# A change to a kernel

A Trainium2 kernel in Tile. Each change is traced through the code before it is run; then its result is given, and at the end why.

## The kernel

This version passes the check below. Parts that the changes do not touch are left out, as marked.

~~~python
import math
from contextlib import ExitStack
import numpy as np
import concourse.bass as bass
import concourse.tile as tile
from concourse import mybir
from concourse._compat import with_exitstack
F32 = mybir.dt.float32
I32 = mybir.dt.int32
SP = mybir.EngineType.SP
SYNC = mybir.DependencyInfo(mybir.DependencyClass.Sync, mybir.DependencyReason.DATA)
AF = mybir.ActivationFunctionType
ALU = mybir.AluOpType
AX = mybir.AxisListType
PSUM = bass.MemoryType.PSUM
P = 128
S, T, C = 16, 256, 128
H, D = 16, 8
BS = 64
NE, HID = 8, 512
NHC = HID // P
NQ = T // BS
NG = S // 2
TQ = NG * P
CH = 512
NTOK = NQ * TQ
TOP = 2
TT = 256
LISTED = 2
def full(n):
    return (TOP * n * TQ - (NE - 1) * TT) // TT
ALL = (TOP * NTOK + (NE - 1) * TT) // TT
LISTS = [full(LISTED)] + [full(n) - full(n - 1) for n in range(LISTED + 1, NQ)]
LISTS.append(ALL - sum(LISTS))
KMAX = max(LISTS)
READY = [sum(LISTS[:-1]) + NE - 1] * LISTED
READY += [(TOP * n * TQ + NE * (TT - 1)) // TT for n in range(LISTED + 1, NQ + 1)]
NJ = NTOK // TT
RW = 132
EPS = 1e-5
SCALE = float(np.float32(1.0 / math.sqrt(D)))
RW_SCALE = 0.5 / math.sqrt(12)
NEG = -1e30
K_ID, K_HM, K_PM, K_M4, K_BIAS, K_DESC = 0, 128, 132, 148, 164, 196
K_ONE, K_TRI, K_STEP, K_LOW, K_NUM = 204, 332, 460, 476, 540
K_DEST = K_NUM + KMAX
K_PAD = K_DEST + TOP * NQ * NG
K_ROW = K_PAD + 2 * KMAX
K_FIRST = K_ROW + 2
K_END = K_FIRST + NE
B_Q, B_K, B_TOR, B_IQ, B_IK, B_IV = range(6)
def _constants():
    p = np.arange(P)[:, None]
    h = np.arange(H)[None, :]
    c = np.zeros((P, K_END), np.float32)
    c[:, K_ID : K_ID + P] = np.eye(P)
    c[:, K_HM : K_HM + 4] = (p // D) % 4 == np.arange(4)[None, :]
    c[:, K_PM : K_PM + H] = p // 64 == h % 2
    c[:, K_M4 : K_M4 + H] = p // 32 == h % 4
    eye = np.eye(S)
    band = eye + np.roll(eye, 1, axis=1) + np.roll(eye, -1, axis=1)
    pair = np.full((32, 32), NEG)
    pair[:S, :S] = band
    pair[S:, S:] = band
    c[:, K_BIAS : K_BIAS + 32] = np.tile(pair, (4, 1))
    c[:, K_DESC : K_DESC + NE] = NE - np.arange(NE)
    c[:, K_ONE : K_ONE + P] = 1.0
    c[:, K_TRI : K_TRI + P] = (p < np.arange(P)[None, :]) - 1.0
    c[:, K_STEP : K_STEP + NJ] = TT * np.arange(NJ)
    c[:, K_LOW : K_LOW + NE * NE] = np.tril(np.ones((NE, NE))).reshape(1, -1)
    c[:, K_NUM : K_NUM + KMAX] = TT * np.arange(KMAX)
    place = np.arange(NQ * NG)[None, :, None] * P + p[:, :, None]
    c[:, K_DEST : K_DEST + TOP * NQ * NG] = (TOP * place + np.arange(TOP)).reshape(P, -1)
    pad = TOP * NTOK + TT * np.arange(KMAX)[None, :, None] + 2 * p[:, :, None] + np.arange(2)
    c[:, K_PAD : K_PAD + 2 * KMAX] = pad.reshape(P, 2 * KMAX)
    c[:, K_ROW : K_ROW + 2] = 2 * p + np.arange(2)
    c[:, K_FIRST : K_FIRST + NE] = NTOK * np.arange(NE)
    return c
@with_exitstack
# ... lines 80 to 98 left out
):
    nc = tc.nc
    const = ctx.enter_context(tc.tile_pool(name="const", bufs=1))
    p1 = ctx.enter_context(tc.tile_pool(name="p1", bufs=1))
    p2 = ctx.enter_context(tc.tile_pool(name="p2", bufs=2))
    p6 = ctx.enter_context(tc.tile_pool(name="p6", bufs=6))
    p3 = ctx.enter_context(tc.tile_pool(name="p3", bufs=3))
    dram = ctx.enter_context(tc.tile_pool(name="dram", bufs=1, space=bass.MemoryType.DRAM))
    ps_gu = ctx.enter_context(tc.tile_pool(name="ps_gu", bufs=3, space=PSUM))
    ps_acc = ctx.enter_context(tc.tile_pool(name="ps_acc", bufs=1, space=PSUM))
    ps_sc = ctx.enter_context(tc.tile_pool(name="ps_sc", bufs=2, space=PSUM))
    ps_mm = ctx.enter_context(tc.tile_pool(name="ps_mm", bufs=2, space=PSUM))
    xq = [const.tile([P, NG, C], F32, name=f"xq{q}") for q in range(NQ)]
    def load_x(q, gs):
        return [
            nc.sync.dma_start(
                out=xq[q][s2 * BS : (s2 + 1) * BS, gs],
                in_=x.rearrange("(g s) t c -> s t g c", s=2)[s2, q * BS : (q + 1) * BS, gs],
            )
            for s2 in range(2)
        ]
    def load(name, src, shape, engine):
        t = const.tile(shape, F32, name=name)
        late.append(engine.dma_start(out=t, in_=src))
        return t
    late = []
# ... lines 125 to 141 left out
    ob_bc = load("ob_bc", out_b.partition_broadcast(P), [P, C], nc.sync)
    def const_of(at, n):
        return k_late[:, at - K_DESC : at - K_DESC + n]
    ident = k_sb[:, K_ID : K_ID + P]
# ... lines 146 to 148 left out
    minus_half = const.tile([P, NG], F32, name="minus_half")
    nc.gpsimd.memset(minus_half, -0.5)
    def value_tiles(name, n, mask):
        tiles = [const.tile([P, n, H, D + 1], F32, name=f"{name}{i}") for i in range(2)]
        for t in tiles:
            for j in range(n):
                nc.gpsimd.tensor_copy(t[:, j, :, D], mask)
        return tiles
# ... lines 157 to 160 left out
    ones = const_of(K_ONE, P)
    tri = const_of(K_TRI, P)
    step = const_of(K_STEP, NJ)
    low = const_of(K_LOW, NE * NE).rearrange("p (a b) -> p a b", b=NE)
    pads = const_of(K_PAD, 2 * KMAX).rearrange("p (i b) -> p i b", b=2)
    in_tile = const_of(K_ROW, 2)
    number = const_of(K_NUM, KMAX)
    first_row = const_of(K_FIRST, NE)
    no_pads = const.tile([P, 2], F32, name="no_pads")
    nc.gpsimd.memset(no_pads, 0.0)
    none_done = const.tile([P, NE], F32, name="none_done")
    nc.gpsimd.memset(none_done, 0.0)
    rows = [const.tile([P, NG, TOP, RW], F32, name=f"rows{i}") for i in range(2)]
    for t in rows:
        nc.gpsimd.memset(t[:, :, :, C + 1 : RW], 0.0)
    runs = [const.tile([P, NG + NG, NE], F32, name=f"runs{i}") for i in range(2)]
    for t in runs:
        nc.gpsimd.memset(t[:, 0:NG], 0.0)
    sorted_in = [dram.tile([NE * NTOK, RW], F32, name=f"sorted_in{i}") for i in range(2)]
    results = [dram.tile([TOP * NTOK + KMAX * TT, C], F32, name=f"results{i}") for i in range(2)]
    zero = const.tile([P, TT // P * RW], F32, name="zero")
    nc.gpsimd.memset(zero, 0.0)
    def fill(layer):
        put = nc.sync.dma_start(
            out=sorted_in[layer]
            .rearrange("(e n) r -> e (n r)", e=NE)[:, 0 : TT * RW]
            .rearrange("e (p r) -> p e r", p=P),
            in_=zero.unsqueeze(1).to_broadcast([P, NE, TT // P * RW]),
        )
        before[layer] = [put.ins]
        late.append(put)
    before, after, puts = {}, {}, {}
    for layer in range(2):
        fill(layer)
    def follow(ins, others):
        for other in others:
            tc.add_manual_dep(ins, other.name, SYNC, reason="rows by places read at run time")
    beat, att_last = [None], [None]
    arrived = [None]
    def behind_now(put):
        if beat[0] is not None:
            follow(put.ins, beat)
        return put
    def psum(name):
        return ps_mm.tile([P, 512], F32, tag="mm", name=name)
    def layernorm_t(q, halves, name, put, keep=None, own=None):
        mv = p2.tile([P, NG, 2], F32, tag="mv", name=f"mv_{name}")
        rstd = p2.tile([P, NG], F32, tag="rstd", name=f"rs_{name}")
        ln = {}
        for half in halves:
            stats = p2.tile([P, 4, 6], F32, tag="stats", name=f"st_{name}_{half}")
# ... lines 212 to 218 left out
            veps = p2.tile([P, 4], F32, tag="veps", name=f"ve_{name}_{half}")
# ... lines 220 to 222 left out
        for half in halves:
            if keep is None:
                ln[half] = p2.tile([P, 4, C], F32, tag="ln", name=f"ln_{name}_{half}")
# ... lines 226 to 239 left out
        for half in halves:
# ... lines 241 to 248 left out
            yield
    def add_row(q, half, row):
        xs = xq[q][:, 4 * half : 4 * half + 4]
        nc.gpsimd.tensor_tensor(xs, xs, row.unsqueeze(1).to_broadcast([P, 4, C]), ALU.add)
    q_scale = const.tile([P, 4], F32, name="q_scale")
# ... lines 254 to 259 left out
    for col in (B_Q, B_IQ):
        q_bias[col] = const.tile([P, 4], F32, name=f"q_bias{col}")
        nc.vector.tensor_scalar(q_bias[col], q_scale, b_sb[:, col : col + 1], None, ALU.mult)
    def queries(qT, src, w, col, name):
        pq = psum(f"q_{name}")
        nc.tensor.matmul(pq, lhsT=w, rhs=src, start=True, stop=True)
        for r in range(4):
            nc.scalar.activation(
                qT[:, :, r, :], pq.rearrange("p (a k) -> p a k", k=qT.shape[3]),
                AF.Identity, bias=q_bias[col][:, r : r + 1], scale=q_scale[:, r : r + 1],
            )
    def keys(kx, src, w, col, name):
        pk = psum(f"k_{name}")
        nc.tensor.matmul(pk, lhsT=w, rhs=src, start=True, stop=True)
        kT = p2.tile([P, CH], F32, tag="kT", name=f"kT_{name}")
        nc.scalar.activation(kT, pk, AF.Identity, bias=b_sb[:, col : col + 1])
        yield
        for j in range(4):
            behind_now(nc.vector.tensor_scalar(kx[:, j, :], kT, head_masks[j], None, ALU.mult))
    def spread(t, pt, n):
        k = P // n
        return (
            t, pt.rearrange("p (a k) -> p a k", k=k).unsqueeze(2).to_broadcast([P, CH // k, n, k])
        )
    def values(vt, src, g, n, w, name):
        pv = psum(f"v_{name}")
        for a in range(n):
# ... lines 287 to 298 left out
    def divided(o, name):
        o = o.rearrange("p (h d) -> p h d", d=D + 1)
        rec = p2.tile([P, H], F32, tag="rec", name=f"rec_{name}")
        nc.vector.reciprocal(rec, o[:, :, D])
        att = p2.tile([P, H, D], F32, tag="att", name=f"att_{name}")
        att_last[0] = nc.vector.tensor_tensor(
            att, o[:, :, 0:D], rec.unsqueeze(2).to_broadcast([P, H, D]), ALU.mult
        ).ins
        return att.rearrange("p h d -> p (h d)")
    ready = {}
    def prepare_a(q, half):
        n = f"A{q}_{half}"
        lnT = p2.tile([P, CH // BS, 2, BS], F32, tag="src", name=f"lnT_{n}")
        qT = p2.tile([P, CH // BS, 4, BS], F32, tag="qT", name=f"q_{n}")
        kx = p2.tile([P, 4, CH], F32, tag="kx", name=f"k_{n}")
        def put(_, pt):
            nc.scalar.copy(*spread(lnT, pt, 2))
        yield from layernorm_t(q, [half], n, put, own=lambda half: add_row(q, half, bv_bc))
        yield from keys(kx, lnT[:, :, 0], wk_sb, B_K, n)
        queries(qT, lnT[:, :, 0], wq_sb, B_Q, n)
        ready[q, half] = lnT, qT, kx
        yield
    def attention_a(q, half):
        lnT, qT, kx = ready.pop((q, half))
        for g in range(4 * half, 4 * half + 4):
# ... lines 324 to 327 left out
            ex = p2.tile([P, 2, 8, BS], F32, tag="ex", name=f"ex_{n}")
            for b in range(2):
                sc = ps_sc.tile([P, 512], F32, tag="sc", name=f"sc_{n}_{b}")
# ... lines 331 to 339 left out
                mx = p3.tile([P, 16], F32, tag="mx", name=f"mx_{n}_{b}")
# ... lines 341 to 347 left out
            eT = p2.tile([P, 2, 4, P], F32, tag="eT", name=f"eT_{n}")
# ... lines 349 to 371 left out
    def normal_b(q):
        lnT = p1.tile([P, BS, S], F32, tag="lnT", name=f"lnB_{q}")
        def put(half, pt):
            nc.scalar.copy(
                lnT.rearrange("c t s -> c s t")[:, 8 * half : 8 * half + 8, :],
                pt.rearrange("c (s t) -> c s t", t=BS),
            )
        yield from layernorm_t(
            q, range(2), f"B{q}", put, own=lambda half: add_row(q, half, ob_bc)
        )
        ready[q] = lnT.rearrange("c t s -> c (t s)")
    def prepare_b(q, half):
        n = f"B{q}_{half}"
        xt = p2.tile([P, CH // 32, 4, 32], F32, tag="src", name=f"xt_{n}")
        qT = p2.tile([P, CH // 32, 4, 32], F32, tag="qT", name=f"q_{n}")
        kx = p2.tile([P, 4, CH], F32, tag="kx", name=f"k_{n}")
        px = psum(f"xt_{n}")
        nc.tensor.matmul(
            px, lhsT=wt_sb, rhs=ready[q][:, half * CH : (half + 1) * CH], start=True, stop=True
        )
        nc.scalar.activation(
            *spread(xt, px, 4), AF.Identity, bias=b_sb[:, B_TOR : B_TOR + 1]
        )
        yield
        yield from keys(kx, xt[:, :, 0], wi_sb[:, P : 2 * P], B_IK, n)
        queries(qT, xt[:, :, 0], wi_sb[:, 0:P], B_IQ, n)
        ready[q, half] = xt, qT, kx
        yield
    outs = {}
    def attention_b(q, half):
        xt, qT, kx = ready.pop((q, half))
        if half == 0:
            outs[q] = p1.tile([P, S, BS], F32, tag="oT", name=f"oT_{q}")
        oT = outs[q]
        def turn(g, att):
            pot = psum(f"ot_B{q}_{g}")
            nc.tensor.transpose(pot[:, 0:P], att, ident)
            nc.scalar.activation(
                oT.rearrange("c s t -> c t s")[:, 8 * g : 8 * g + 8, :],
                pot[:, 0:P].rearrange("c (t s) -> c t s", s=S),
                AF.Identity, bias=b_sb[:, B_IV : B_IV + 1],
            )
        pending = None
        for dg in range(2 * half, 2 * half + 2):
# ... lines 416 to 419 left out
            ex = p2.tile([P, 2, H, 32], F32, tag="ex", name=f"ex_B{q}_{dg}")
            for gg in range(2):
                g = 2 * dg + gg
                n = f"B{q}_{dg}_{gg}"
                sc = ps_sc.tile([P, 512], F32, tag="sc", name=f"sc_{n}")
# ... lines 425 to 432 left out
                sb = p2.tile([P, H, 32], F32, tag="sb", name=f"sb_{n}")
# ... lines 434 to 438 left out
                mx = p3.tile([P, 16], F32, tag="mx", name=f"mx_{n}")
# ... lines 440 to 445 left out
            for gg in range(2):
# ... lines 447 to 455 left out
                eT = p2.tile([P, 2, 4, P], F32, tag="eT", name=f"eT_{n}")
# ... lines 457 to 476 left out
    def finish_b(q):
        oT = outs.pop(q)
        for half in range(2):
            py = psum(f"y_B{q}_{half}")
            for i in range(4):
                s0 = 2 * (4 * half + i)
                nc.tensor.matmul(
                    py[:, i * P : (i + 1) * P],
                    lhsT=oT[:, s0 : s0 + 2, :].rearrange("c s t -> c (s t)"),
                    rhs=wo_sb, start=True, stop=True,
                )
            xs = xq[q][:, 4 * half : 4 * half + 4, :].rearrange("p g c -> p (g c)")
            nc.vector.tensor_tensor(xs, py, xs, ALU.add)
    tables, ends, dones = {}, {}, {}
    def router(layer, q):
        n = f"F{layer}_{q}"
        row = rows[q % 2]
        pl = psum(f"lg_{n}")
        lnT = p1.tile([P, TQ], F32, tag="lnF", name=f"ln_{n}")
        def put(half, pt):
            nc.scalar.copy(lnT[:, half * CH : (half + 1) * CH], pt)
        def keep(g):
            return row[:, g, 0, 0:C]
# ... lines 500 to 506 left out
        at = K_DEST + q * TOP * NG
# ... lines 508 to 512 left out
        lg = p1.tile([P, NG, NE], F32, tag="lg", name=f"lgs_{n}")
        behind_now(nc.vector.tensor_copy(lg.rearrange("p g e -> p (g e)"), pl[:, 0 : NG * NE]))
        def wide(t):
            return t.unsqueeze(2).to_broadcast([P, NG, NE])
        hots = p1.tile([P, TOP, NG, NE], F32, tag="hots", name=f"hots_{n}")
        def largest(values, i):
            top = p1.tile([P, NG], F32, tag=f"top{i}", name=f"top{i}_{n}")
            nc.vector.tensor_reduce(top, values, AX.X, ALU.max)
            hot = hots[:, i]
            nc.vector.tensor_tensor(hot, values, wide(top), ALU.is_equal)
            nc.vector.tensor_tensor(
                hot, hot, desc.unsqueeze(1).to_broadcast([P, NG, NE]), ALU.mult
            )
            first = p1.tile([P, NG], F32, tag=f"first{i}", name=f"first{i}_{n}")
            nc.vector.tensor_reduce(first, hot, AX.X, ALU.max)
            nc.vector.tensor_tensor(hot, hot, wide(first), ALU.is_equal)
            return top, hot
        v1, hot1 = largest(lg, 0)
        rest = p1.tile([P, NG, NE], F32, tag="rest", name=f"rest_{n}")
# ... lines 532 to 534 left out
        ratio = p1.tile([P, NG], F32, tag="ratio", name=f"ratio_{n}")
        behind_now(nc.vector.tensor_tensor(ratio, v2, v1, ALU.subtract))
        nc.scalar.activation(ratio, ratio, AF.Exp)
        first, last = runs
        nc.vector.tensor_tensor(first[:, NG:], hot1, hot2, ALU.add)
        taken = p1.tile([P, NG, NE], F32, tag="taken", name=f"taken_{n}")
# ... lines 541 to 548 left out
        w1 = p1.tile([P, NG], F32, tag="w1", name=f"w1_{n}")
# ... lines 550 to 568 left out
        ends[layer, q] = p2.tile([P, NE], F32, tag=f"end{q}", name=f"end_{n}")
        behind_now(nc.vector.tensor_tensor(ends[layer, q], start, pn[:, 0:NE], ALU.add))
        place = p1.tile([P, NG, NE], F32, tag="place", name=f"place_{n}")
# ... lines 572 to 578 left out
        pos = p1.tile([P, TOP, NG], F32, tag="pos", name=f"pos_{n}")
        nc.vector.tensor_reduce(pos, hots, AX.X, ALU.add)
        pos_i = p2.tile([P, TOP, NG], I32, tag="pos_i", name=f"pos_i_{n}")
# ... lines 582 to 599 left out
    def tile_tables(layer, li):
        K, last = LISTS[li], li == len(LISTS) - 1
        C, V = li + 1, (li + 1) * NE
        end = ends[layer, LISTED - 1 + li]
        def small(name, shape, dtype=F32):
            return p1.tile(shape, dtype, tag=f"tab_{name}", name=f"{name}_{layer}_{li}")
        def by_tile(name):
            t = small(name, [P, KMAX * (len(LISTS) * NE - 1)])
            return t[:, 0 : K * (V - 1)].rearrange("p (k v) -> p k v", v=V - 1)
        def each(t):
            return t.unsqueeze(1).to_broadcast([P, C, NE])
        bound = small("bound", [P, 1 + len(LISTS), NE])
        upper = bound[:, 1 : 1 + C]
        done = none_done if li == 0 else dones[layer, li - 1]
        count = small("count", [P, len(LISTS) + 1, NE])
# ... lines 615 to 619 left out
        if not last:
            n = C + 1
            nc.vector.tensor_scalar(count[:, C], count[:, C - 1], float(1 - TT), None, ALU.add)
        over = small("over", [P, (len(LISTS) + 1) * NE, NJ])[:, 0 : n * NE]
        nc.vector.tensor_tensor(
            over,
            count[:, 0:n].rearrange("p c e -> p (c e)").unsqueeze(2).to_broadcast(
                [P, n * NE, NJ]
            ),
            step.unsqueeze(1).to_broadcast([P, n * NE, NJ]), ALU.is_gt,
        )
        whole = small("whole", [P, len(LISTS) + 1, NE])
# ... lines 632 to 635 left out
        nc.vector.tensor_scalar(whole[:, 0:n], whole[:, 0:n], float(TT), None, ALU.mult)
        if not last:
            nc.vector.tensor_tensor(whole[:, 0:C], whole[:, 0:C], each(whole[:, C]), ALU.min)
        nc.vector.tensor_tensor(upper, whole[:, 0:C], each(done), ALU.max)
# ... lines 640 to 653 left out
        base = small("base", [P, len(LISTS), NE])[:, 0:C]
        nc.vector.tensor_tensor(base, upto[:, 0:C], tiles, ALU.subtract)
        at = small("at", [P, 3, len(LISTS), NE])
# ... lines 657 to 659 left out
        if last:
            nc.vector.scalar_tensor_tensor(
                at[:, 1, 0:C], each(end), float(-TT), each(first_row), ALU.add, ALU.max
            )
            nc.vector.tensor_copy(at[:, 2, 0:C], each(end))
        else:
            dones[layer, li] = p2.tile([P, NE], F32, tag="done", name=f"done_{layer}_{li}")
            nc.vector.tensor_scalar(base, base, -1.0, float(K * TT), ALU.mult, ALU.add)
# ... lines 668 to 673 left out
        past = by_tile("past")
        flat = upto.rearrange("p c e -> p (c e)")
        nc.vector.tensor_tensor(
            past, number[:, 0:K].unsqueeze(2).to_broadcast([P, K, V - 1]),
            flat[:, 0 : V - 1].unsqueeze(1).to_broadcast([P, K, V - 1]), ALU.is_ge,
        )
        work = by_tile("work")
# ... lines 681 to 686 left out
        found = small("found", [P, 3, KMAX])[:, :, 0:K]
# ... lines 688 to 693 left out
        row = found[:, 0]
        nc.vector.tensor_tensor(row, row, number[:, 0:K], ALU.add)
# ... lines 696 to 708 left out
        tab_i = p2.tile([1, 2, KMAX], I32, tag=f"tab_i{last}", name=f"tab_i_{layer}_{li}")
        nc.vector.tensor_copy(tab_i[:, :, 0:K], tab)
        behind = None
        if last:
            nc.vector.tensor_tensor(row, row, start, ALU.subtract)
            nc.vector.tensor_tensor(found[:, 2], found[:, 2], start, ALU.subtract)
            behind = p2.tile([P, K, 2], F32, tag="behind", name=f"behind_{layer}")
            here = in_tile.unsqueeze(1).to_broadcast([P, K, 2])
            other = small("other", [P, K, 2])
            nc.vector.tensor_tensor(
                behind, here, row.unsqueeze(2).to_broadcast([P, K, 2]), ALU.is_lt
            )
            nc.vector.tensor_tensor(
                other, here, found[:, 2].unsqueeze(2).to_broadcast([P, K, 2]), ALU.is_ge
            )
# ... lines 724 to 727 left out
    def experts(layer):
        def fetch(li, i):
            n = f"{layer}_{li}_{i}"
            t = p3.tile([P, 2, RW], F32, tag="xin", name=f"xin_{n}")
            tab_i, behind = tables[layer, li]
            row = nc.values_load(
                tab_i[0:1, 1, i : i + 1], engines=[SP], min_val=0, max_val=NE * NTOK - TT,
                skip_runtime_bounds_check_because="no tile is behind the last expert's region",
            )
            got = nc.sync.dma_start(
                out=t.rearrange("p b r -> p (b r)"),
                in_=sorted_in[layer][bass.ds(row, TT)].rearrange("(p b) r -> p (b r)", b=2),
            )
            known = [put for q in range(LISTED + li) for put in after[layer, q]]
            assert len(known) == (LISTED + li) * TOP * NG
            key = f"rows_{layer}"
            tc.declare_no_dep(
                got.ins, group=key, keep=known, reason="rows that the list did not know"
            )
            tc.add_to_no_dep_group(key, got.ins)
            follow(got.ins, known)
            e = nc.values_load(
                tab_i[0:1, 0, i : i + 1], engines=[SP], min_val=0, max_val=NE - 1,
                skip_runtime_bounds_check_because="a count of at most NE - 1 experts",
            )
            w = p3.tile([P, 3, HID], F32, tag="w", name=f"w_{n}")
            nc.sync.dma_start(out=w[:, 0], in_=wg[bass.ds(e, 1)].rearrange("e c h -> (e c) h"))
            nc.sync.dma_start(out=w[:, 1], in_=wu[bass.ds(e, 1)].rearrange("e c h -> (e c) h"))
            nc.sync.dma_start(
                out=w[:, 2].rearrange("p (n c) -> p n c", c=C),
                in_=wd[bass.ds(e, 1)].rearrange("e (n p) c -> p (e n) c", p=P),
            )
            return t, w, no_pads if behind is None else behind[:, i]
        def turned(li, i, t):
            s = f"{layer}_{li}"
            pt = psum(f"xt_{s}_{i}")
            for b in range(2):
                nc.tensor.transpose(pt[:, b * P : (b + 1) * P], t[:, b, 0:C], ident)
            xT = p2.tile([P, TT], F32, tag="xT", name=f"xT_{s}_{i}")
            nc.scalar.copy(xT, pt[:, 0:TT])
            return xT
        def down(li, i, t, w, elsewhere, acc, pair, h):
            for j in range(2):
                hc = 2 * pair + j
                nc.tensor.matmul(
                    acc[:, 0:TT], lhsT=w[:, 2, hc * P : (hc + 1) * P],
                    rhs=h[:, j * TT : (j + 1) * TT],
                    start=(hc == 0), stop=(hc == NHC - 1),
                )
            if pair == 1:
                n = f"{layer}_{li}_{i}"
                yT = p2.tile([P, TT], F32, tag="yT", name=f"yT_{n}")
                nc.scalar.copy(yT, acc[:, 0:TT])
                py = psum(f"y_{n}")
                for b in range(2):
                    nc.tensor.transpose(
                        py[:, b * P : (b + 1) * P], yT[:, b * P : (b + 1) * P], ident
                    )
                y = p6.tile([P, 2, C], F32, tag="y", name=f"yo_{n}")
                for b in range(2):
                    nc.scalar.activation(
                        y[:, b, :], py[:, b * P : (b + 1) * P], AF.Identity,
                        scale=t[:, b, C : C + 1],
                    )
                to = p6.tile([P, 2], I32, tag="to", name=f"to_{n}")
                nc.vector.tensor_tensor(to, t[:, :, C + 1], elsewhere, ALU.max)
                for b in range(2):
                    put_row = nc.gpsimd.indirect_dma_start(
                        out=results[layer],
                        out_offset=bass.IndirectOffsetOnAxis(
                            ap=to[:, b : b + 1], axis=0
                        ),
                        in_=y[:, b, :], in_offset=None,
                    )
                    key = f"result_{layer}"
                    tc.declare_no_dep(put_row.ins, group=key, reason="rows of different places")
                    tc.add_to_no_dep_group(key, put_row.ins)
                    puts.setdefault(layer, []).append(put_row.ins)
        todo = [(li, i) for li, k in enumerate(LISTS) for i in range(k)]
        fetched = [fetch(*todo[0]), fetch(*todo[1])]
        xT = turned(*todo[0], fetched[0][0])
        pending = None
        for at, (li, i) in enumerate(todo):
            t, w, elsewhere = fetched.pop(0)
            s = f"{layer}_{li}"
            acc = ps_acc.tile([P, 512], F32, tag="acc", name=f"acc_{s}_{i}")
            for pair in range(2):
                m = f"{s}_{i}_{pair}"
                pg = ps_gu.tile([P, CH], F32, tag="gu", name=f"g_{m}")
                pu = ps_gu.tile([P, CH], F32, tag="gu", name=f"u_{m}")
                for k, p in ((0, pg), (1, pu)):
                    for j in range(2):
                        hs = slice((2 * pair + j) * P, (2 * pair + j + 1) * P)
                        nc.tensor.matmul(
                            p[:, j * TT : (j + 1) * TT], lhsT=w[:, k, hs], rhs=xT,
                            start=True, stop=True,
                        )
                th = p2.tile([P, CH], F32, tag="th", name=f"th_{m}")
                nc.scalar.activation(th, pg, AF.Tanh, scale=0.5)
                nc.vector.scalar_tensor_tensor(th, th, 1.0, pg, ALU.add, ALU.mult)
                h = p3.tile([P, CH], F32, tag="h", name=f"h_{m}")
# ... lines 829 to 831 left out
                pending = (li, i, t, w, elsewhere, acc, pair, h)
                if pair == 0 and at + 2 < len(todo):
                    fetched.append(fetch(*todo[at + 2]))
                if pair == 0 and at + 1 < len(todo):
# ... lines 836 to 840 left out
    def combine(layer, part):
        q, gs = part // 2, slice(4 * (part % 2), 4 * (part % 2) + 4)
        rows_of = slice(part * 4 * P * TOP, (part + 1) * 4 * P * TOP)
        t = p2.tile([P, 4, TOP, C], F32, tag="back", name=f"back_{layer}_{part}")
# ... lines 845 to 848 left out
        known = puts[layer][: 2 * READY[q]]
# ... lines 850 to 863 left out
    STEPS = [4 * 6, 2 * 10]
    CHOSEN = 14
    ROUTER = CHOSEN + TOP * NG + 4
    EARLY = 2 * sum(LISTS[:-1]) - 4
    BESIDE = EARLY - CHOSEN // 2 - (ROUTER - CHOSEN) // 2
    LEAD = 3
    UNITS = 2 * ALL + 1
    BEGIN = [min(2 * n + 1 + LEAD, UNITS) for n in READY]
    tiles, unit = {}, {}
    def units(layer, upto):
        while unit[layer] < upto:
            unit[layer] += 1
            next(tiles[layer])
            yield
    def run(gen):
        for _ in gen:
            pass
    def weave(main, *sides):
        taken = [0] * len(sides)
        for k, _ in enumerate(main):
            for i, (side, count, first, last) in enumerate(sides):
                while taken[i] < min(count * max(k + 1 - first, 0) // (last - first), count):
                    taken[i] += 1
                    next(side, None)
        for i, (side, count, _, _) in enumerate(sides):
            for _ in range(count - taken[i]):
                next(side, None)
    def begin_b(q):
        for part in range(2 * q, 2 * q + 2):
            combine(0, part)
            yield
        yield from normal_b(q)
        yield from prepare_b(q, 0)
    BEGIN_A, BEGIN_B = 5 + 2, 2 + 10 + 3
    AHEAD = 8
    FAST = ROUTER * 3 // 4
    FIRST = BEGIN[0] + AHEAD
    GOAL = [FIRST + (BEGIN[2] - FIRST) * (k + 1) // 3 for k in range(3)]
    GOAL += [BEGIN[2] + (UNITS - BEGIN[2]) * (k + 1) // 3 for k in range(3)]
    OWN = {5: BESIDE // 4, 6: BESIDE * 5 // 8, 7: BESIDE}
    for layer in range(2):
# ... lines 905 to 916 left out
        for hq in range(2 * NQ):
# ... lines 918 to 941 left out
            if layer == 1:
                finish_b(q)
                if q == NQ - 2:
                    weave(begin_b(q + 1), (units(1, AHEAD), AHEAD, 0, BEGIN_B))
            routing = router(layer, q)
        for k, _ in enumerate(routing):
# ... lines 948 to 952 left out
        for part in range(2 * q, 2 * q + 2):
            combine(1, part)
def kernel(**inputs):
# ... lines 956 to 980 left out
    for name, v in arrays.items():
        v = np.ascontiguousarray(v)
        in_map[f"in_{name}"] = v
        args.append(
            nc.dram_tensor(f"in_{name}", v.shape, F32, kind="ExternalInput").ap()
        )
    args.append(nc.dram_tensor("out_x", (S, T, C), F32, kind="ExternalOutput").ap())
# ... lines 988 to 992 left out
~~~

## The check

Each version is built for the chip and then run in the instruction-level simulator with its race detector on. The run must end, and the outputs must be finite and agree with the reference within bounds. A version can fail by a data race, a semaphore race, a deadlock, NaN or inf, wrong values, a read of memory that it has not written, or a refusal by the build. The simulator fills memory that was never written with NaN and refuses most reads of bytes that still belong to an earlier tile. Tile gives a tile its slot at its first write; tiles of one tag take their slots in the order in which the code first writes them, while other ready work may be reordered; a deadlock over slots is found when the kernel is built. The race detector takes semaphore waits and drains, with what follows from them, as order. Queue order serves between TensorE's matmuls and transposes, except in the row-tile case below; on another engine it does not order a compute instruction's write after an earlier compute instruction's read, whatever the distance. It also counts as data races, when nothing orders them, two engines on one PSUM bank and 32-partition quadrant, reads included; two matmuls from different row tiles of one tiling mode into one bank and quadrant; and two Pool instructions in which different Q7 cores both read or both write the same 16 partitions, the cores being counted from each operand's start partition. A wait on an engine's compute instruction covers its earlier compute instructions. Most reads of SBUF or PSUM bytes last written under another tensor's name are refused, padding included.

## Change 1, to the kernel above

~~~diff
--- before.py
+++ after.py
@@ -26,27 +26,31 @@
 NTOK = NQ * TQ
 TOP = 2
 TT = 256
+TS = P
 LISTED = 2
 def full(n):
     return (TOP * n * TQ - (NE - 1) * TT) // TT
-ALL = (TOP * NTOK + (NE - 1) * TT) // TT
+UNITS = (TOP * NTOK + (NE - 1) * TS) // TS
 LISTS = [full(LISTED)] + [full(n) - full(n - 1) for n in range(LISTED + 1, NQ)]
-LISTS.append(ALL - sum(LISTS))
+LISTS.append(UNITS - sum(LISTS) * (TT // TS))
+SIZES = [TT] * (len(LISTS) - 1) + [TS]
 KMAX = max(LISTS)
-READY = [sum(LISTS[:-1]) + NE - 1] * LISTED
-READY += [(TOP * n * TQ + NE * (TT - 1)) // TT for n in range(LISTED + 1, NQ + 1)]
-NJ = NTOK // TT
+LARGE = sum(LISTS[:-1]) * (TT // TS)
+READY = [LARGE + (NE - 1) * (TT // TS)] * LISTED
+READY += [(TOP * n * TQ + NE * (TS - 1)) // TS for n in range(LISTED + 1, NQ + 1)]
+AHEAD = 3
+NJ = NTOK // TS
 RW = 132
 EPS = 1e-5
 SCALE = float(np.float32(1.0 / math.sqrt(D)))
 RW_SCALE = 0.5 / math.sqrt(12)
 NEG = -1e30
 K_ID, K_HM, K_PM, K_M4, K_BIAS, K_DESC = 0, 128, 132, 148, 164, 196
-K_ONE, K_TRI, K_STEP, K_LOW, K_NUM = 204, 332, 460, 476, 540
+K_ONE, K_TRI, K_STEP, K_LOW, K_NUM = 204, 332, 460, 492, 556
 K_DEST = K_NUM + KMAX
 K_PAD = K_DEST + TOP * NQ * NG
-K_ROW = K_PAD + 2 * KMAX
-K_FIRST = K_ROW + 2
+K_ROW = K_PAD + KMAX
+K_FIRST = K_ROW + 1
 K_END = K_FIRST + NE
 B_Q, B_K, B_TOR, B_IQ, B_IK, B_IV = range(6)
 def _constants():
@@ -66,14 +70,13 @@
     c[:, K_DESC : K_DESC + NE] = NE - np.arange(NE)
     c[:, K_ONE : K_ONE + P] = 1.0
     c[:, K_TRI : K_TRI + P] = (p < np.arange(P)[None, :]) - 1.0
-    c[:, K_STEP : K_STEP + NJ] = TT * np.arange(NJ)
+    c[:, K_STEP : K_STEP + NJ] = TS * np.arange(NJ)
     c[:, K_LOW : K_LOW + NE * NE] = np.tril(np.ones((NE, NE))).reshape(1, -1)
-    c[:, K_NUM : K_NUM + KMAX] = TT * np.arange(KMAX)
+    c[:, K_NUM : K_NUM + KMAX] = TS * np.arange(KMAX)
     place = np.arange(NQ * NG)[None, :, None] * P + p[:, :, None]
     c[:, K_DEST : K_DEST + TOP * NQ * NG] = (TOP * place + np.arange(TOP)).reshape(P, -1)
-    pad = TOP * NTOK + TT * np.arange(KMAX)[None, :, None] + 2 * p[:, :, None] + np.arange(2)
-    c[:, K_PAD : K_PAD + 2 * KMAX] = pad.reshape(P, 2 * KMAX)
-    c[:, K_ROW : K_ROW + 2] = 2 * p + np.arange(2)
+    c[:, K_PAD : K_PAD + KMAX] = TOP * NTOK + TS * np.arange(KMAX)[None, :] + p
+    c[:, K_ROW : K_ROW + 1] = p
     c[:, K_FIRST : K_FIRST + NE] = NTOK * np.arange(NE)
     return c
 @with_exitstack
@@ -103,6 +106,7 @@
     p2 = ctx.enter_context(tc.tile_pool(name="p2", bufs=2))
     p6 = ctx.enter_context(tc.tile_pool(name="p6", bufs=6))
     p3 = ctx.enter_context(tc.tile_pool(name="p3", bufs=3))
+    p_in = ctx.enter_context(tc.tile_pool(name="p_in", bufs=2 + AHEAD))
     dram = ctx.enter_context(tc.tile_pool(name="dram", bufs=1, space=bass.MemoryType.DRAM))
     ps_gu = ctx.enter_context(tc.tile_pool(name="ps_gu", bufs=3, space=PSUM))
     ps_acc = ctx.enter_context(tc.tile_pool(name="ps_acc", bufs=1, space=PSUM))
@@ -160,38 +164,47 @@
     vb = value_tiles("vb", 4, mask_b)
     ones = const_of(K_ONE, P)
     tri = const_of(K_TRI, P)
-    step = const_of(K_STEP, NJ)
     low = const_of(K_LOW, NE * NE).rearrange("p (a b) -> p a b", b=NE)
-    pads = const_of(K_PAD, 2 * KMAX).rearrange("p (i b) -> p i b", b=2)
-    in_tile = const_of(K_ROW, 2)
-    number = const_of(K_NUM, KMAX)
+    pads = const_of(K_PAD, KMAX)
+    in_tile = const_of(K_ROW, 1)
     first_row = const_of(K_FIRST, NE)
     no_pads = const.tile([P, 2], F32, name="no_pads")
     nc.gpsimd.memset(no_pads, 0.0)
     none_done = const.tile([P, NE], F32, name="none_done")
     nc.gpsimd.memset(none_done, 0.0)
-    rows = [const.tile([P, NG, TOP, RW], F32, name=f"rows{i}") for i in range(2)]
-    for t in rows:
-        nc.gpsimd.memset(t[:, :, :, C + 1 : RW], 0.0)
+    row = const.tile([P, NG, TOP, RW], F32, name="rows")
+    nc.gpsimd.memset(row[:, :, :, C + 1 : RW], 0.0)
     runs = [const.tile([P, NG + NG, NE], F32, name=f"runs{i}") for i in range(2)]
     for t in runs:
         nc.gpsimd.memset(t[:, 0:NG], 0.0)
     sorted_in = [dram.tile([NE * NTOK, RW], F32, name=f"sorted_in{i}") for i in range(2)]
-    results = [dram.tile([TOP * NTOK + KMAX * TT, C], F32, name=f"results{i}") for i in range(2)]
-    zero = const.tile([P, TT // P * RW], F32, name="zero")
+    results = [dram.tile([TOP * NTOK + KMAX * TS, C], F32, name=f"results{i}") for i in range(2)]
+    w_all = dram.tile([NE, P, 3 * HID], F32, name="w_all")
+    zero = const.tile([P, RW], F32, name="zero")
     nc.gpsimd.memset(zero, 0.0)
     def fill(layer):
         put = nc.sync.dma_start(
             out=sorted_in[layer]
-            .rearrange("(e n) r -> e (n r)", e=NE)[:, 0 : TT * RW]
+            .rearrange("(e n) r -> e (n r)", e=NE)[:, 0 : TS * RW]
             .rearrange("e (p r) -> p e r", p=P),
-            in_=zero.unsqueeze(1).to_broadcast([P, NE, TT // P * RW]),
+            in_=zero.unsqueeze(1).to_broadcast([P, NE, RW]),
         )
         before[layer] = [put.ins]
         late.append(put)
     before, after, puts = {}, {}, {}
     for layer in range(2):
         fill(layer)
+    for i, src in enumerate((wg, wu)):
+        late.append(
+            nc.sync.dma_start(out=w_all[:, :, i * HID : (i + 1) * HID], in_=src)
+        )
+    for n in range(NHC):
+        late.append(
+            nc.sync.dma_start(
+                out=w_all[:, :, 2 * HID + n * C : 2 * HID + (n + 1) * C],
+                in_=wd[:, n * P : (n + 1) * P, :],
+            )
+        )
     def follow(ins, others):
         for other in others:
             tc.add_manual_dep(ins, other.name, SYNC, reason="rows by places read at run time")
@@ -490,7 +503,6 @@
     tables, ends, dones = {}, {}, {}
     def router(layer, q):
         n = f"F{layer}_{q}"
-        row = rows[q % 2]
         pl = psum(f"lg_{n}")
         lnT = p1.tile([P, TQ], F32, tag="lnF", name=f"ln_{n}")
         def put(half, pt):
@@ -598,14 +610,16 @@
             if next(listing, listing) is None:
                 yield
     def tile_tables(layer, li):
-        K, last = LISTS[li], li == len(LISTS) - 1
+        K, size, last = LISTS[li], SIZES[li], li == len(LISTS) - 1
         C, V = li + 1, (li + 1) * NE
         end = ends[layer, LISTED - 1 + li]
         def small(name, shape, dtype=F32):
             return p1.tile(shape, dtype, tag=f"tab_{name}", name=f"{name}_{layer}_{li}")
-        def by_tile(name):
-            t = small(name, [P, KMAX * (len(LISTS) * NE - 1)])
-            return t[:, 0 : K * (V - 1)].rearrange("p (k v) -> p k v", v=V - 1)
+        def table(name, n, v):
+            t = small(name, [P, max(KMAX, NJ) * len(LISTS) * NE])
+            return t[:, 0 : n * v].rearrange("p (n v) -> p n v", v=v)
+        def steps(at, n):
+            return const_of(at, n * size // TS).rearrange("p (n b) -> p n b", b=size // TS)[:, :, 0]
         def each(t):
             return t.unsqueeze(1).to_broadcast([P, C, NE])
         bound = small("bound", [P, 1 + len(LISTS), NE])
@@ -619,21 +633,22 @@
         n = C
         if not last:
             n = C + 1
-            nc.vector.tensor_scalar(count[:, C], count[:, C - 1], float(1 - TT), None, ALU.add)
-        over = small("over", [P, (len(LISTS) + 1) * NE, NJ])[:, 0 : n * NE]
+            nc.vector.tensor_scalar(count[:, C], count[:, C - 1], float(1 - size), None, ALU.add)
+        nj = NTOK // size
+        over = table("work", n * NE, nj)
         nc.vector.tensor_tensor(
             over,
             count[:, 0:n].rearrange("p c e -> p (c e)").unsqueeze(2).to_broadcast(
-                [P, n * NE, NJ]
+                [P, n * NE, nj]
             ),
-            step.unsqueeze(1).to_broadcast([P, n * NE, NJ]), ALU.is_gt,
+            steps(K_STEP, nj).unsqueeze(1).to_broadcast([P, n * NE, nj]), ALU.is_gt,
         )
         whole = small("whole", [P, len(LISTS) + 1, NE])
         nc.vector.tensor_reduce(
             whole[:, 0:n].rearrange("p c e -> p (c e)"), over, AX.X, ALU.add
         )
         behind_now(nc.vector.tensor_copy(bound[:, 0], done))
-        nc.vector.tensor_scalar(whole[:, 0:n], whole[:, 0:n], float(TT), None, ALU.mult)
+        nc.vector.tensor_scalar(whole[:, 0:n], whole[:, 0:n], float(size), None, ALU.mult)
         if not last:
             nc.vector.tensor_tensor(whole[:, 0:C], whole[:, 0:C], each(whole[:, C]), ALU.min)
         nc.vector.tensor_tensor(upper, whole[:, 0:C], each(done), ALU.max)
@@ -659,25 +674,25 @@
         yield
         if last:
             nc.vector.scalar_tensor_tensor(
-                at[:, 1, 0:C], each(end), float(-TT), each(first_row), ALU.add, ALU.max
+                at[:, 1, 0:C], each(end), float(-size), each(first_row), ALU.add, ALU.max
             )
             nc.vector.tensor_copy(at[:, 2, 0:C], each(end))
         else:
             dones[layer, li] = p2.tile([P, NE], F32, tag="done", name=f"done_{layer}_{li}")
-            nc.vector.tensor_scalar(base, base, -1.0, float(K * TT), ALU.mult, ALU.add)
+            nc.vector.tensor_scalar(base, base, -1.0, float(K * size), ALU.mult, ALU.add)
             nc.vector.tensor_scalar(base, base, 0.0, None, ALU.max)
             nc.vector.tensor_tensor(base, base, tiles, ALU.min)
             taken = done
             for c in range(C):
                 nc.vector.tensor_tensor(dones[layer, li], taken, base[:, c], ALU.add)
                 taken = dones[layer, li]
-        past = by_tile("past")
+        past = table("past", K, V - 1)
         flat = upto.rearrange("p c e -> p (c e)")
         nc.vector.tensor_tensor(
-            past, number[:, 0:K].unsqueeze(2).to_broadcast([P, K, V - 1]),
+            past, steps(K_NUM, K).unsqueeze(2).to_broadcast([P, K, V - 1]),
             flat[:, 0 : V - 1].unsqueeze(1).to_broadcast([P, K, V - 1]), ALU.is_ge,
         )
-        work = by_tile("work")
+        work = table("work", K, V - 1)
         rise = small("rise", [P, 3, len(LISTS) * NE - 1])[:, :, 0 : V - 1]
         n = 3 if last else 1
         flat = at.rearrange("p i c e -> p i (c e)")
@@ -692,7 +707,7 @@
             nc.vector.tensor_reduce(found[:, i], work, AX.X, ALU.add)
             nc.vector.tensor_scalar(found[:, i], found[:, i], flat[:, i, 0:1], None, ALU.add)
         row = found[:, 0]
-        nc.vector.tensor_tensor(row, row, number[:, 0:K], ALU.add)
+        nc.vector.tensor_tensor(row, row, steps(K_NUM, K), ALU.add)
         tab = small("tab", [1, 2, KMAX])[:, :, 0:K]
         nc.vector.tensor_reduce(tab[:, 0], past[0:1], AX.X, ALU.add)
         for c in range(1, C):
@@ -712,15 +727,11 @@
         if last:
             nc.vector.tensor_tensor(row, row, start, ALU.subtract)
             nc.vector.tensor_tensor(found[:, 2], found[:, 2], start, ALU.subtract)
-            behind = p2.tile([P, K, 2], F32, tag="behind", name=f"behind_{layer}")
-            here = in_tile.unsqueeze(1).to_broadcast([P, K, 2])
-            other = small("other", [P, K, 2])
-            nc.vector.tensor_tensor(
-                behind, here, row.unsqueeze(2).to_broadcast([P, K, 2]), ALU.is_lt
-            )
-            nc.vector.tensor_tensor(
-                other, here, found[:, 2].unsqueeze(2).to_broadcast([P, K, 2]), ALU.is_ge
-            )
+            behind = p2.tile([P, K], F32, tag="behind", name=f"behind_{layer}")
+            here = in_tile.to_broadcast([P, K])
+            other = small("other", [P, K])
+            nc.vector.tensor_tensor(behind, here, row, ALU.is_lt)
+            nc.vector.tensor_tensor(other, here, found[:, 2], ALU.is_ge)
             nc.vector.tensor_tensor(behind, behind, other, ALU.max)
             nc.vector.tensor_tensor(behind, behind, pads, ALU.mult)
         tables[layer, li] = tab_i, behind
@@ -728,15 +739,16 @@
     def experts(layer):
         def fetch(li, i):
             n = f"{layer}_{li}_{i}"
-            t = p3.tile([P, 2, RW], F32, tag="xin", name=f"xin_{n}")
+            size = SIZES[li]
+            t = p_in.tile([P, TT // P, RW], F32, tag="xin", name=f"xin_{n}")
             tab_i, behind = tables[layer, li]
             row = nc.values_load(
-                tab_i[0:1, 1, i : i + 1], engines=[SP], min_val=0, max_val=NE * NTOK - TT,
+                tab_i[0:1, 1, i : i + 1], engines=[SP], min_val=0, max_val=NE * NTOK - size,
                 skip_runtime_bounds_check_because="no tile is behind the last expert's region",
             )
             got = nc.sync.dma_start(
-                out=t.rearrange("p b r -> p (b r)"),
-                in_=sorted_in[layer][bass.ds(row, TT)].rearrange("(p b) r -> p (b r)", b=2),
+                out=t[:, 0 : size // P].rearrange("p b r -> p (b r)"),
+                in_=sorted_in[layer][bass.ds(row, size)].rearrange("(p b) r -> p (b r)", p=P),
             )
             known = [put for q in range(LISTED + li) for put in after[layer, q]]
             assert len(known) == (LISTED + li) * TOP * NG
@@ -750,48 +762,50 @@
                 tab_i[0:1, 0, i : i + 1], engines=[SP], min_val=0, max_val=NE - 1,
                 skip_runtime_bounds_check_because="a count of at most NE - 1 experts",
             )
-            w = p3.tile([P, 3, HID], F32, tag="w", name=f"w_{n}")
-            nc.sync.dma_start(out=w[:, 0], in_=wg[bass.ds(e, 1)].rearrange("e c h -> (e c) h"))
-            nc.sync.dma_start(out=w[:, 1], in_=wu[bass.ds(e, 1)].rearrange("e c h -> (e c) h"))
+            w = p_in.tile([P, 3, HID], F32, tag="w", name=f"w_{n}")
             nc.sync.dma_start(
-                out=w[:, 2].rearrange("p (n c) -> p n c", c=C),
-                in_=wd[bass.ds(e, 1)].rearrange("e (n p) c -> p (e n) c", p=P),
-            )
-            return t, w, no_pads if behind is None else behind[:, i]
+                out=w.rearrange("p i h -> p (i h)"),
+                in_=w_all[bass.ds(e, 1)].rearrange("e p h -> (e p) h"),
+            )
+            return t, w, no_pads if behind is None else behind[:, i : i + 1]
         def turned(li, i, t):
             s = f"{layer}_{li}"
+            size = SIZES[li]
             pt = psum(f"xt_{s}_{i}")
-            for b in range(2):
+            for b in range(size // P):
                 nc.tensor.transpose(pt[:, b * P : (b + 1) * P], t[:, b, 0:C], ident)
             xT = p2.tile([P, TT], F32, tag="xT", name=f"xT_{s}_{i}")
-            nc.scalar.copy(xT, pt[:, 0:TT])
+            nc.scalar.copy(xT[:, 0:size], pt[:, 0:size])
             return xT
-        def down(li, i, t, w, elsewhere, acc, pair, h):
-            for j in range(2):
-                hc = 2 * pair + j
+        def down(li, i, t, w, elsewhere, acc, hcs, h):
+            size = SIZES[li]
+            for j, hc in enumerate(hcs):
                 nc.tensor.matmul(
-                    acc[:, 0:TT], lhsT=w[:, 2, hc * P : (hc + 1) * P],
-                    rhs=h[:, j * TT : (j + 1) * TT],
+                    acc[:, 0:size], lhsT=w[:, 2, hc * P : (hc + 1) * P],
+                    rhs=h[:, j * size : (j + 1) * size],
                     start=(hc == 0), stop=(hc == NHC - 1),
                 )
-            if pair == 1:
+            if hcs[-1] == NHC - 1:
                 n = f"{layer}_{li}_{i}"
                 yT = p2.tile([P, TT], F32, tag="yT", name=f"yT_{n}")
-                nc.scalar.copy(yT, acc[:, 0:TT])
+                nc.scalar.copy(yT[:, 0:size], acc[:, 0:size])
                 py = psum(f"y_{n}")
-                for b in range(2):
+                bs = range(size // P)
+                for b in bs:
                     nc.tensor.transpose(
                         py[:, b * P : (b + 1) * P], yT[:, b * P : (b + 1) * P], ident
                     )
-                y = p6.tile([P, 2, C], F32, tag="y", name=f"yo_{n}")
-                for b in range(2):
+                y = p6.tile([P, TT // P, C], F32, tag="y", name=f"yo_{n}")
+                for b in bs:
                     nc.scalar.activation(
                         y[:, b, :], py[:, b * P : (b + 1) * P], AF.Identity,
                         scale=t[:, b, C : C + 1],
                     )
-                to = p6.tile([P, 2], I32, tag="to", name=f"to_{n}")
-                nc.vector.tensor_tensor(to, t[:, :, C + 1], elsewhere, ALU.max)
-                for b in range(2):
+                to = p6.tile([P, TT // P], I32, tag="to", name=f"to_{n}")
+                nc.vector.tensor_tensor(
+                    to[:, 0 : len(bs)], t[:, 0 : len(bs), C + 1], elsewhere, ALU.max
+                )
+                for b in bs:
                     put_row = nc.gpsimd.indirect_dma_start(
                         out=results[layer],
                         out_offset=bass.IndirectOffsetOnAxis(
@@ -804,22 +818,29 @@
                     tc.add_to_no_dep_group(key, put_row.ins)
                     puts.setdefault(layer, []).append(put_row.ins)
         todo = [(li, i) for li, k in enumerate(LISTS) for i in range(k)]
-        fetched = [fetch(*todo[0]), fetch(*todo[1])]
-        xT = turned(*todo[0], fetched[0][0])
+        fetched = []
+        begun = 0
         pending = None
         for at, (li, i) in enumerate(todo):
+            size = SIZES[li]
+            n = CH // size
+            s = f"{layer}_{li}"
+            if at == 0:
+                fetched += [fetch(*todo[0]), fetch(*todo[1])]
+                begun = 2
+                xT = turned(*todo[0], fetched[0][0])
             t, w, elsewhere = fetched.pop(0)
-            s = f"{layer}_{li}"
             acc = ps_acc.tile([P, 512], F32, tag="acc", name=f"acc_{s}_{i}")
-            for pair in range(2):
-                m = f"{s}_{i}_{pair}"
+            for part in range(NHC // n):
+                m = f"{s}_{i}_{part}"
+                hcs = range(n * part, n * part + n)
                 pg = ps_gu.tile([P, CH], F32, tag="gu", name=f"g_{m}")
                 pu = ps_gu.tile([P, CH], F32, tag="gu", name=f"u_{m}")
                 for k, p in ((0, pg), (1, pu)):
-                    for j in range(2):
-                        hs = slice((2 * pair + j) * P, (2 * pair + j + 1) * P)
+                    for j, hc in enumerate(hcs):
                         nc.tensor.matmul(
-                            p[:, j * TT : (j + 1) * TT], lhsT=w[:, k, hs], rhs=xT,
+                            p[:, j * size : (j + 1) * size],
+                            lhsT=w[:, k, hc * P : (hc + 1) * P], rhs=xT[:, 0:size],
                             start=True, stop=True,
                         )
                 th = p2.tile([P, CH], F32, tag="th", name=f"th_{m}")
@@ -829,10 +850,12 @@
                 beat[0] = nc.vector.tensor_tensor(h, th, pu, ALU.mult).ins
                 if pending is not None:
                     down(*pending)
-                pending = (li, i, t, w, elsewhere, acc, pair, h)
-                if pair == 0 and at + 2 < len(todo):
-                    fetched.append(fetch(*todo[at + 2]))
-                if pair == 0 and at + 1 < len(todo):
+                pending = (li, i, t, w, elsewhere, acc, hcs, h)
+                wanted = at + 2 if size == TT else min(begun + 1, at + AHEAD)
+                while begun < len(todo) and part == 0 and begun <= wanted:
+                    fetched.append(fetch(*todo[begun]))
+                    begun += 1
+                if part == 0 and at + 1 < len(todo):
                     xT_next = turned(*todo[at + 1], fetched[0][0])
                 yield
             xT = xT_next
@@ -846,7 +869,7 @@
             out=t.rearrange("p g k c -> p g (k c)"),
             in_=results[layer][rows_of].rearrange("(g p k) c -> p g (k c)", p=P, k=TOP),
         )
-        known = puts[layer][: 2 * READY[q]]
+        known = puts[layer][: READY[q]]
         key = f"result_{layer}"
         tc.declare_no_dep(got.ins, group=key, keep=known, reason="rows of tiles done before")
         tc.add_to_no_dep_group(key, got.ins)
@@ -864,11 +887,11 @@
     STEPS = [4 * 6, 2 * 10]
     CHOSEN = 14
     ROUTER = CHOSEN + TOP * NG + 4
-    EARLY = 2 * sum(LISTS[:-1]) - 4
+    EARLY = LARGE - 4
     BESIDE = EARLY - CHOSEN // 2 - (ROUTER - CHOSEN) // 2
     LEAD = 3
-    UNITS = 2 * ALL + 1
-    BEGIN = [min(2 * n + 1 + LEAD, UNITS) for n in READY]
+    STEPPED = UNITS + 1
+    BEGIN = [min(n + 1 + LEAD, STEPPED) for n in READY]
     tiles, unit = {}, {}
     def units(layer, upto):
         while unit[layer] < upto:
@@ -895,11 +918,11 @@
         yield from normal_b(q)
         yield from prepare_b(q, 0)
     BEGIN_A, BEGIN_B = 5 + 2, 2 + 10 + 3
-    AHEAD = 8
+    ALONE = 8
     FAST = ROUTER * 3 // 4
-    FIRST = BEGIN[0] + AHEAD
+    FIRST = BEGIN[0] + ALONE
     GOAL = [FIRST + (BEGIN[2] - FIRST) * (k + 1) // 3 for k in range(3)]
-    GOAL += [BEGIN[2] + (UNITS - BEGIN[2]) * (k + 1) // 3 for k in range(3)]
+    GOAL += [BEGIN[2] + (STEPPED - BEGIN[2]) * (k + 1) // 3 for k in range(3)]
     OWN = {5: BESIDE // 4, 6: BESIDE * 5 // 8, 7: BESIDE}
     for layer in range(2):
         tiles[layer], unit[layer] = experts(layer), 0
@@ -942,7 +965,7 @@
             if layer == 1:
                 finish_b(q)
                 if q == NQ - 2:
-                    weave(begin_b(q + 1), (units(1, AHEAD), AHEAD, 0, BEGIN_B))
+                    weave(begin_b(q + 1), (units(1, ALONE), ALONE, 0, BEGIN_B))
             routing = router(layer, q)
         for k, _ in enumerate(routing):
             if unit[layer] < EARLY and k % 2:
~~~

### Trace

1. Hunks in the diff's order.
 - Constants: `TS`, `UNITS`, `SIZES`, `LARGE`, `READY`, a module-level `AHEAD = 3`, `NJ`, and the `K_*` offsets change.
 - `_constants`: step, number, pad and row columns now go by `TS`.
 - Pools: new `p_in` with five slots for tags "xin" and "w".
 - Setup: one `row` tile replaces `rows`; `results` and `zero` are resized; a new DRAM tile `w_all` is filled by six DMAs.
 - `router` loses its local `row`.
 - `tile_tables`: per-list `size`, `table`, `steps`; `over` moves to tag "tab_work"; `behind` becomes [P, K].
 - `experts`: tiles of 256 or 128 rows, one weight DMA, a new prefetch rule.
 - `combine` and the schedule: counts in units of 128 rows, `AHEAD` becomes `ALONE`, the local `UNITS` becomes `STEPPED`.

2. Numbers. `NTOK` = 4096 and `TQ` = 1024. `full(n)` = 8n-7, so the large lists are 9 and 8. `UNITS` = (8192+896)//128 = 71. The last list has 71-34 = 37 tiles, so `LISTS` = [9, 8, 37], `KMAX` = 37, `LARGE` = 34 and `READY` = [48, 48, 55, 71]. `K_STEP` 460 plus 32 gives 492, plus 64 gives 556, which matches the printed offsets. The columns end at 556+37+64+37+1+8 = 703.

3. Do 37 small tiles suffice? Eight experts' counts sum to 8192, and rounding each up to 128 adds at most seven whole tiles: 64+7 = 71 units, 34 of them in large tiles. Large tiles hold whole 256-row pieces only, because `whole[:, 0:C]` is cut by `each(whole[:, C])`, the floor count. Enough.

4. Is quarter 0 or 1 complete after 48 puts? Level 0 has at most 23 rounded-up large tiles. If its capped upper bounds use all 17 large tiles, at most 6 remain, or 12 units. Otherwise the remaining experts have the same floor at both levels. That cannot hold for all eight unless the level-1 floors sum to at most 16, and `full(3)` = 17 forbids it. Seven experts with under 256 rows each give 14 units, and 34+14 = 48. Quarter 2: (6144+1016)//128 = 55. The slice `puts[layer][: READY[q]]` matches, since a large tile appends two puts and a small one appends one.

5. Table shapes. `table` holds max(37, 32)*24 = 888 floats. `over` is 16x16, 24x16, then 24x32 = 768. `past` is at most 37*23 = 851. `steps(K_STEP, 16)` takes 32 columns and keeps every second: 0, 256, and so on. `steps(K_NUM, 9)` takes 18 of 37. For the last list b = 1. All views are inside their tiles.

6. "tab_work" in a pool of one slot is now used twice per call. Could the second use wait for ever? `over` is last read by the `tensor_reduce` into `whole`, written before `work` is first written, and nothing printed reads `over` later. The repeated tile name writes the same slot in sequence, and `work` is written before it is read. Names such as `q_{n}` already serve both an SBUF and a PSUM tile. No cycle.

7. Pads. `pads` is [P, 37], holding 8192+128i+p; the largest value is 8192+4608+127 = 12927, below 8192+37*128 = 12928. `in_tile` is p, matching a small tile laid out with b = 1. Large tiles keep row 2p+b and use `no_pads` [P, 2]. For small tiles `to[:, 0:1]`, `t[:, 0:1, C + 1]` and `behind[:, i : i + 1]` are all [P, 1].

8. Unwritten rows? A small tile starts no later than max(end-128, first row). An expert with fewer than 128 rows reads its first 128 rows, which `fill` zeroes with `0 : TS * RW`. The last list waits for all four quarters' puts (`LISTED + li` = 4). Large tiles read whole pieces already known. No NaN enters here.

9. `w_all`. wg and wu fill columns 0:512 and 512:1024 as [8,128,512]. wd's four row blocks fill 1024+128n as [8,128,128]. The read `w_all[bass.ds(e, 1)]` gives [128,1536] into w as [P,3,512], the same arrangement as the former three loads. Tile orders the reads after these writes, as no group excludes them. The longest row is far from any descriptor count limit.

10. Single `row`. The next router's writes must wait for the earlier scatters' reads of SBUF. Layernorm writes are not in any no-dep group, so Tile's tracking orders them. Columns C+1 onward are memset once; the scatters themselves are left out in part.

11. Prefetch, by hand. At 0: fetch 0, 1, pop 0, then fetch 2. At 15: fetch 17, the first of list 2, in unit 31, after `EARLY` = 30, as before. At 16: fetch 18. At 17 (small): `begun` = 19, `wanted` = min(20, 20), so fetch 19 and 20. At 18: `wanted` = min(22, 21), so fetch 21. At 70: none are left. The previous tile's `down` is written before these fetches, so at most four tiles are live in five slots. `fetched[0]` is always tile at+1.

12. Matmuls. Small: n = 4, one part, four 128-column pieces fill the 512 of pg and pu. Then `down` runs hc 0 to 3 in one call, start at 0, stop at 3, into `acc[:, 0:128]`. Large: parts (0,1) and (2,3), as before. Starts in one bank clear bits but nothing there accumulates later. In the gate and up banks every matmul begins and ends its own columns. PSUM pools stay 3+1+2+2 = 8 banks.

13. Schedule. `BEGIN` = [52, 52, 59, 72]. Unit u writes the puts of unit u-1, and n+1+3 covers that. `FIRST` = 60, so the first three goals are each 59: a negative difference floored. `units` then simply ends, and a negative `count` in `weave` does nothing. Goals then run 63, 67, 72, which includes the final step that writes the last `down`. The lines that spend the goals are left out; a surviving use of the old `UNITS` or `AHEAD` cannot be judged. With the local `AHEAD` renamed, `2 + AHEAD` reads the module's 3.

14. SBUF. Changes: w +12288, xin +2112, tab_work and tab_past about +3056, tab_over -2048, rows -8448, zero -528, small ones about +850; net near +7.3 KB. A sum in bytes over the printed tiles, with likely shapes for the unseen loads and small tables: const about 41500, p1 23400, p2 97900, p3 6300, p6 6300, p_in 36000, total about 211400. The Trainium skill's SBUF page leaves roughly 208 KiB, 212992 bytes, after the descriptor scratch. It fits by about 1.5 KB, but the total rests partly on lines left out.

15. Weighing. No printed line gives a race, a wrong index, an unwritten read or a slot cycle. The riskiest new access is the small tile's read of `sorted_in`, closed by the zeroed `0 : TS * RW` and the clamp with `float(-size)`. The riskiest total is SBUF space, which the sum puts just inside. The forecast is a pass, with a build refusal for space as the main alternative.

Verdict before the run: it passes the check (chance of passing: 77 in 100).

### Result

The version passed the check. It also gave the right result on a Trainium2 chip.

## Why change 1 passed

A near version produced NaN or inf:

~~~text
NonfiniteError: sorted_in0_153 has 1848 nan elements, 5.46875%
~~~

From that version to this one:

~~~diff
--- before.py
+++ after.py
@@ -47,5 +47,5 @@
 NEG = -1e30
 K_ID, K_HM, K_PM, K_M4, K_BIAS, K_DESC = 0, 128, 132, 148, 164, 196
-K_ONE, K_TRI, K_STEP, K_LOW, K_NUM = 204, 332, 460, 476, 540
+K_ONE, K_TRI, K_STEP, K_LOW, K_NUM = 204, 332, 460, 492, 556
 K_DEST = K_NUM + KMAX
 K_PAD = K_DEST + TOP * NQ * NG
~~~

The code's rule decides the case: the slices of `_constants` must not overlap, and a later assignment wins. `NJ = NTOK // TS` is 32, so the steps fill columns 460 to 491. The line `K_ONE, K_TRI, K_STEP, K_LOW, K_NUM = 204, 332, 460, 492, 556` starts `low` just behind them. In the kernel before the change `NJ` was 16 and 460+16 = 476, so the old offset was right there.

The near version keeps 476 and 540, so the triangle of zeros and ones overwrites step columns 476 to 491. Large lists read every second column through `steps(K_STEP, nj)`, so entries 8 to 15 of 16 become 0 or 1. Any count above 1 then passes all eight, and `whole` gains up to eight tiles of 256 rows. The floor count used in `each(whole[:, C])` is inflated too, so the cap fails, and the list likely names tiles beyond the rows scattered so far.

The message fits: 1848 elements at 5.46875% mean 33792 = 256*132 elements, one large tile's read of `sorted_in` in layer 0, with 14 rows of 132 unwritten. Which expert's tile it was, the message does not say.

The trace in hindsight. Step 2 decided it: "`K_STEP` 460 plus 32 gives 492, plus 64 gives 556" is the count the near version gets wrong, though the step did not say what an overlap would do. Step 11 is false in "At 70: none are left": `todo` has 9+8+37 = 54 entries, so the last index is 53, and the last fetch is written at 50; 71 counts units. Its slot finding stands. Step 15 names the small tile's `sorted_in` read as riskiest, but the near version failed at a large tile's read; that one rests, through step 3's cap by `each(whole[:, C])`, on correct step columns, which neither step cites. Step 14 rested on guessed shapes, steps 10 and 13 partly on left-out lines; the pass settles space and the old names.

To carry over. When a change enlarges one block of a constant table packed by hand-written column offsets, recompute every later offset from the new widths, and follow an overlap to the counts and addresses derived from it.
